# A change to a kernel

A Trainium2 kernel in raw Bass. Each change is traced through the code before it is run; then its result is given, and at the end why.

## The inputs

From the reference program:

~~~python
kernel_name = 'mk_flamingo_gated_d2_seqx_r4_555cb6'
~~~

The reference program's inputs, by name, type and shape:

~~~text
x: float32 [1, 2048, 256]
ctx_768: float32 [1, 1601, 192]
g_xattn: float32 [2]
g_ffn: float32 [2]
L0_xattn_Wq: float32 [256, 256]
L0_xattn_bq: float32 [256]
L0_xattn_Wkv: float32 [512, 192]
L0_xattn_bkv: float32 [512]
L0_xattn_Wo: float32 [256, 256]
L0_xattn_bo: float32 [256]
L0_ffn_gate_w: float32 [8, 256]
L0_ffn_shared_gate: float32 [512, 256]
L0_ffn_shared_up: float32 [512, 256]
L0_ffn_shared_down: float32 [256, 512]
L0_ffn_r_gate: float32 [8, 512, 256]
L0_ffn_r_up: float32 [8, 512, 256]
L0_ffn_r_down: float32 [8, 256, 512]
L1_xattn_Wq: float32 [256, 256]
L1_xattn_bq: float32 [256]
L1_xattn_Wk: float32 [192, 256]
L1_xattn_bk: float32 [256]
L1_xattn_Wv: float32 [192, 256]
L1_xattn_bv: float32 [256]
L1_xattn_W1: float32 [256, 512]
L1_xattn_b1: float32 [512]
L1_xattn_W2: float32 [512, 256]
L1_xattn_b2: float32 [256]
L1_ffn_Wg: float32 [256, 8]
L1_ffn_bg: float32 [8]
L1_ffn_W1: float32 [8, 256, 512]
L1_ffn_b1: float32 [8, 512]
L1_ffn_W2: float32 [8, 512, 256]
L1_ffn_b2: float32 [8, 256]
L1_ffn_gamma: float32 [256]
L1_ffn_beta: float32 [256]
~~~

## The kernel

This version passes the check below. Parts that the changes do not touch are left out, as marked.

~~~python
from contextlib import ExitStack
import concourse.bass as bass
from concourse import mybir
F32 = mybir.dt.float32
BF16 = mybir.dt.bfloat16
I32 = mybir.dt.int32
U32 = mybir.dt.uint32
ALU = mybir.AluOpType
ACT = mybir.ActivationFunctionType
AX = mybir.AxisListType
P = 128
S, D = 2048, 256
M, C = 1601, 192
H, DH = 16, 16
# ... lines 15 to 17 left out
SCALE = 1.0 / DH ** 0.5
NT = S // P
KD = D // P
NC = -(-M // P)
MP = NC * P
CH = C // 2
QB = 512
NB = S // QB
TB = QB // P
HG = 4
NG = H // HG
KB = MP // 4
KLAST = M - 3 * KB
VW = 32
ROWS = 6 * DH
# ... lines 33 to 38 stand in the diff
MW = (M - 1) // 4 + 1
SAFE = 40.0
KSLOT = [0, 1, 2, 0, 1, 0]
QSLOT = [0, 1, 2, 1, 2, 2]
RUNS = [(0, 0, 0, 3), (3, 0, 1, 2), (5, 0, 2, 1)]
NL = 2 * (S // P) // 4
# ... lines 45 to 53 left out
def build(nc, a, out):
    ctx = ExitStack()
    with ctx:
        def sb(name, shape, dt=F32):
            return ctx.enter_context(nc.sbuf_tensor(name, shape, dt))
        layers = [Layer(0), Layer(1)]
        k_img = [nc.dram_tensor(f"k_img{l}", [3, DH, H, MP], BF16).ap() for l in range(2)]
        q_img = [nc.dram_tensor(f"q_img{l}", [3, DH, H, S], BF16).ap() for l in range(2)]
# ... lines 62 to 79 left out
        tops = sb("tops", [1, 4])
        unsafe = sb("unsafe", [P, 1], I32)
        iota8 = sb("iota8", [P, E])
        iota_tile = sb("iota_tile", [P, 48])
        gates = sb("gates", [P, 4])
        tgate = sb("tgate", [P, 4])
        wqkv = sb("wqkv", [P, 4, 2 * D])
        wq = wqkv[:, 0, :].rearrange("p (k d) -> p k d", d=D)
# ... lines 88 to 94 stand in the diff
        b2 = sb("b2", [P, 2, D])
        rw = sb("rw", [P, KD, E])
        rb = sb("rb", [P, E])
        stats = sb("stats", [P, 2 * TB, 6])
        mv = sb("mv", [P, 2 * TB, 2])
        var_e = sb("var_e", [P, 2 * TB])
# ... lines 101 to 105 left out
        arena = sb("arena", [P, 28672])
        work = sb("work", [P, 5632])
        def view(region, at, shape, dt=F32):
            n = 1
            for s in shape:
                n *= s
            words = n if dt != BF16 else n // 2
            v = region[:, at:at + words]
            if dt != F32:
                v = v.bitcast(dt)
            if len(shape) == 2:
                v = v.rearrange("p (a b) -> p a b", b=shape[1])
            elif len(shape) == 3:
                v = v.rearrange("p (a b c) -> p a b c", b=shape[1], c=shape[2])
            return v, at + words
        q2, at = view(arena, 0, [H, QB], BF16)
        k2, at = view(arena, at, [H, MP], BF16)
        v_aug, at = view(arena, at, [NC, H, VW])
        PROBS = at
        probs, at = [None] * RING, PROBS
        for i in range(4):
            probs[i], at = view(arena, at, [2, QB])
        for i in range(2):
# ... lines 129 to 139 stand in the diff
                part[i][j], at = view(work, at, [KD, QB], BF16)
        rest, at = view(work, at, [KD, QB])
        squares, at = view(work, at, [2, KD, QB], BF16)
        at = 0
        top_neg = work[:, 0:NT]
        max_full = work[0:NT, NT:NT + P]
        max_rest = work[0:NT, NT + P:NT + 2 * P]
        max_parts = [work[0:NT, NT + (4 + i) * P // 2:NT + (5 + i) * P // 2].bitcast(BF16) for i in range(SHIFT)]
        pv_sb, at = view(work, at, [QB])
        sums, at = view(work, at, [QB])
        o_norm, at = view(work, at, [2, QB])
        oT, at = view(work, at, [KD, QB])
        hidT, at = view(work, at, [4, QB])
        y_tmp, at = view(work, at, [2 * D])
        G = KD * F
        g_shared, at = view(arena, 0, [KD, F])
        u_shared, at = view(arena, at, [KD, F])
        d_shared, at = view(arena, at, [4, D])
        w_gate, w_up, w_down, at = [None] * 2, None, None, 3 * G
        w_gate[0], at = view(arena, at, [E, KD, F])
        w_up, at = view(arena, at, [E, KD, F])
        w_down, end_down = view(arena, at, [E, 4, D])
        DOWN_KEPT = (PROBS - at) // (4 * D)
        w_gate[1], at = view(arena, 4 * G, [E, KD, F])
        eb2, at = view(arena, at, [E, D])
        sh_hT, at = view(arena, PROBS, [4, QB])
        sh_act, at = view(arena, at, [2, QB])
        sh_y, at = view(arena, at, [2, D])
        squares1 = [view(arena, end_down, [KD, KB], BF16)[0],
                    view(w1[:, :, :].rearrange("p k n -> p (k n)"), 0, [KD, KB], BF16)[0]]
        got = [view(arena, i * PROBS, [NT, D])[0] for i in range(2)]
        flat = lambda t: t.rearrange("p a b -> p (a b)")
        halves = lambda t: [t[:, k, :] for k in range(KD)]
        rxT = [[halves(t) for t in (hidT[:, 0:KD, :], hidT[:, KD:2 * KD, :], w1[:, :, :],
                                    flat(w2[:, :, :]).rearrange("p (k q) -> p k q", q=QB))],
               [[view(arena, PROBS + 4 * 2 * QB, [QB])[0], y_tmp]] * NB]
        at = 0
# ... lines 177 to 188 left out
        for i in range(2):
            w_now[i][0], _ = view(arena, i * G, [KD, F])
        w_now[0][1], _ = view(arena, 2 * G, [KD, F])
        w_now[1][1], at = view(work, at, [KD, F])
        at = 2 * KD * QB
# ... lines 194 to 199 left out
        full1[1], _ = view(work, 0, [KD, KB])
        rest1, _ = view(work, KD * QB, [KD, KB])
# ... lines 202 to 218 left out
        ps = ctx.enter_context(nc.psum_tensor("ps", [P, 8, 512], F32))
        sems = {}
        def sem(name):
            if name not in sems:
                sems[name] = nc.alloc_semaphore(name)
            return sems[name]
# ... lines 225 to 228 left out
        class Chain:
            def __init__(self, eng, name):
                self.eng, self.sem, self.n = eng, sem(name), 0
            def __call__(self, ins):
                self.n += 1
                ins.then_inc(self.sem, 1)
                self.eng.wait_ge(self.sem, self.n)
# ... lines 236 to 245 left out
        s_wk, s_wv, s_wq, s_kin = ([keep(f"{w}_in{l}") for l in range(2)] for w in ("wk", "wv", "wq", "k2"))
# ... lines 247 to 255 left out
        def project_k(l, ko, n, bank):
            for ki in range(2):
                last = nc.tensor.matmul(ps[:, bank, 0:KB], wk[0:CH + ki, ki, ko * P:(ko + 1) * P],
                                        ctxT[0:CH + ki, ki, n * KB:(n + 1) * KB], start=(ki == 0), stop=(ki == 1))
            return last
        def norm_sums(out, sq, c):
# ... lines 262 to 267 left out
        def store_parts(eng, img, parts, cols, rev, done):
            for j in range(3):
                eng.dma_start(img[2 - j if rev else j].rearrange("(k e) h s -> (e h) k s", k=KD)[:, :, cols],
                              parts[j]).then_inc(done, 16)
        def load_k2(eng, l, g, done):
            rows = k_img[l].rearrange("j d h s -> (j d) h s")
            for i, kj, _, n in RUNS:
                eng.dma_start(k2[i * DH:(i + n) * DH, HG * g:HG * g + HG, :],
                              rows[kj * DH:(kj + n) * DH, HG * g:HG * g + HG, :]).then_inc(done, 16)
        def load_wq(eng, l):
            for k in range(KD):
                eng.dma_start(wq[:, k, :], a[f"wq{l}"][k * P:(k + 1) * P, :]).then_inc(s_wq[l], 16)
            eng.dma_start(bq[:, :], a[f"bq{l}"]).then_inc(s_wq[l], 16)
# ... lines 281 to 286 left out
        def copy_v(c, bank):
            return nc.scalar.activation(v_aug[:, c, :, 0:DH], ps[:, bank, 0:D].rearrange("p (h d) -> p h d", d=DH),
                                        ACT.Copy)
        def pad_v(chain):
            chain(nc.gpsimd.memset(v_aug[:, :, :, DH:VW], 0.0))
            chain(nc.gpsimd.memset(v_aug[:, 0:NC - 1, :, DH:DH + 1], 1.0))
            chain(nc.gpsimd.memset(v_aug[0:M - (NC - 1) * P, NC - 1, :, DH:DH + 1], 1.0))
# ... lines 294 to 311 left out
        def consts_pool(pool):
            chain = Chain(pool, "const_chain")
# ... lines 314 to 328 left out
        def norm_rows(step, src, dst, n=TB):
            for t in range(n):
                last = nc.vector.bn_stats(stats[:, t, :], src(t))
# ... lines 332 to 335 left out
            step(nc.vector.tensor_scalar(var_e[:, 0:n], mv[:, 0:n, 1], EPS, None, ALU.add))
            nc.vector.tensor_scalar(var_h[:, 0:n], var_e[:, 0:n], -0.5, None, ALU.mult)
            step(nc.vector.tensor_scalar(half_bits[:, 0:n], var_e[:, 0:n].bitcast(I32), 1, None,
                                         ALU.logical_shift_right))
            step(nc.vector.tensor_scalar(root_bits[:, 0:n], half_bits[:, 0:n], -1.0, float(0x5F3759DF), ALU.mult,
                                         ALU.add))
            for _ in range(3):
                step(nc.vector.tensor_tensor(newton[:, 0:n], rstd[:, 0:n], rstd[:, 0:n], ALU.mult))
                step(nc.vector.tensor_tensor(newton[:, 0:n], newton[:, 0:n], var_h[:, 0:n], ALU.mult))
                step(nc.vector.scalar_tensor_tensor(out=rstd[:, 0:n], in0=newton[:, 0:n], scalar=1.5,
                                                    in1=rstd[:, 0:n], op0=ALU.add, op1=ALU.mult))
            for t in range(n):
                last = nc.vector.tensor_scalar(dst(t), src(t), mv[:, t, 0:1], rstd[:, t:t + 1], ALU.subtract,
                                               ALU.mult)
            return last
        def layer(L):
            l = L.n
# ... lines 353 to 363 stand in the diff
            s_rw = sem(f"router_in{l}")
            items = [("k", n) for n in range(4)] if l == 0 else []
# ... lines 366 to 371 stand in the diff
                for i, _, qj, n in RUNS:
                    eng.dma_start(q2[i * DH:(i + n) * DH, HG * g:HG * g + HG, :],
                                  rows[qj * DH:(qj + n) * DH, HG * g:HG * g + HG, cols]
                                  ).then_inc(done or s_q2[g], 16)
                eng.dma_start(q2[ROWS:ROWS + SHIFT, HG * g:HG * g + HG, :],
                              shift_dram[l][:, HG * g:HG * g + HG, cols]).then_inc(done or s_q2[g], 16)
            with nc.Block() as block:
                @block.sync
                def _(sp):
                    def store(n):
# ... lines 382 to 389 stand in the diff
                            sp.dma_start(x[:, b * TB:(b + 1) * TB, :], src[:, b * TB:(b + 1) * TB, :]).then_inc(s_x[b], 16)
                        load_x(0)
                        load_x(1)
                        load_wk(sp, 0)
                        for i, cols in enumerate([slice(0, 2 * KB), slice(2 * KB, M)]):
# ... lines 395 to 415 left out
                    for i in range(2):
                        sp.dma_start(b2[:, i, :], spread(a[f"bo{l}"], D)).then_inc(s_w, 16)
                    sp.dma_start(rw[:, :, :], a[f"rw{l}"].rearrange("(k p) n -> p k n", p=P)).then_inc(s_rw, 16)
                    if l == 1:
                        sp.dma_start(rb[:, :], spread(a["rb1"], E)).then_inc(s_rw, 16)
# ... lines 421 to 433 stand in the diff
                    sp.wait_ge(s_w, 16 * (5 if L.mlp else 3))
                @block.scalar
                def _(act):
                    def turned(b):
                        act.wait_ge(s_xt, b + 1)
                        nc.scalar.activation(xnT[b % 2], ps[:, 0:2, :], ACT.Copy).then_inc(s_xtc, 1)
                    def item(n):
# ... lines 441 to 460 stand in the diff
                            copy_v(c, vbank[c]).then_inc(s_va, 1)
                    if l == 0:
                        item(0)
# ... lines 464 to 483 stand in the diff
                    turned(3)
                    item(Q0 + 2)
                    item(Q0 + 3)
                    if l == 0:
                        values(range(7, NC))
# ... lines 489 to 491 left out
                def _(pe):
# ... lines 493 to 500 left out
                                                           xn[:, b * TB + t, k * P:(k + 1) * P], ident[:, :])
                        last.then_inc(s_xt, 1)
                    def item(n):
                        kind, b = items[n]
                        if kind == "k":
# ... lines 506 to 514 stand in the diff
                            else:
                                for ki in range(KD):
                                    last = nc.tensor.matmul(ps[:, bank, :], wq[:, ki, ko * P:(ko + 1) * P],
# ... lines 518 to 524 stand in the diff
                        for c in cs:
                            if c >= 3:
                                pe.wait_ge(s_va, c - 2)
                            project_v(c, vbank[c]).then_inc(s_v, 1)
                    if l == 0:
                        pe.wait_ge(s_wk[0], 48)
                        pe.wait_ge(s_pads, 1)
                        item(0)
                        item(1)
                        item(2)
                        pe.wait_ge(s_wv[0], 48)
                        pe.wait_ge(s_head, 1)
# ... lines 537 to 547 stand in the diff
                        item(4)
                        pe.wait_ge(s_xtc, 2)
                        values(range(4, 7))
                        pe.wait_ge(s_va, 6)
                    else:
                        transpose_block(0)
                        transpose_block(1)
                        pe.wait_ge(s_wq[1], 48)
                        item(0)
                    transpose_block(2)
                    norm(Q0)
                    item(Q0 + 1)
                    transpose_block(3)
                    norm(Q0 + 1)
                    item(Q0 + 2)
                    item(Q0 + 3)
                    norm(Q0 + 2)
# ... lines 565 to 567 left out
                    norm(Q0 + 3)
# ... lines 569 to 576 left out
                def _(dve):
                    chain = Chain(dve, f"prep_chain{l}")
                    def norm_half(i):
                        if l == 0:
                            for b in range(2):
                                dve.wait_ge(s_x[2 * i + b], 16)
# ... lines 583 to 592 stand in the diff
                        nc.vector.tensor_tensor(part[i][2][:, :, 0:w], rest[:, :, 0:w], part[i][1][:, :, 0:w],
                                                ALU.subtract).then_inc(s_sp, 1)
                        dve.wait_ge(s_sp, n + 1)
                    if l == 0:
                        consts_dve()
                        norm_half(0)
                        item(0)
                        dve.wait_ge(s_id, 1)
                        chain(nc.vector.tensor_reduce(head_sum[:, :], ident[:, :].rearrange("p (a h) -> p h a", h=H),
                                                      AX.X, ALU.add))
# ... lines 603 to 610 stand in the diff
                    if l == 0:
                        dve.wait_ge(s_set, 3)
                        chain(nc.vector.tensor_reduce(norms[0][0:KC, 0:4], ps[0:KC, 2, 0:16 * H]
                                                      .rearrange("p (n x) -> p n x", n=4), AX.X, ALU.max))
                    chain(nc.vector.tensor_reduce(norms[l][:, 4:8], ps[:, 2, 16 * H:32 * H]
                                                  .rearrange("p (n x) -> p n x", n=4), AX.X, ALU.max))
                    nc.vector.tensor_reduce(top2[:, :], norms[l][:, :].rearrange("p (a b) -> p a b", a=2), AX.X,
                                            ALU.max).then_inc(s_top, 1)
                    dve.wait_ge(s_turn, 1)
# ... lines 620 to 639 stand in the diff
            s_m1, s_m2, s_m3 = [sem(f"max_part{l}_{i}") for i in range(3)]
            s_re, s_ku = sem(f"q2_again{l}"), sem(f"k2_for_max{l}")
            q_head = q2.rearrange("p h s -> p (h s)")[:, 0:S]
            def keys_in(eng, groups):
                for g in groups:
                    if l == 1 and g == 0:
                        eng.wait_ge(s_kin[1], 64)
                    else:
                        eng.wait_ge(s_k2[g], 48 if g else 64)
            with nc.Block() as block:
                def asked(eng):
                    return eng.If(eng.value_load(unsafe[0:1, 0:1], min_val=0, max_val=1) > 0)
# ... lines 652 to 659 stand in the diff
                        def load_head(h):
                            for i, _, qj, n in RUNS:
                                sp.dma_start(q_head[i * DH:(i + n) * DH, :],
                                             q_img[l].rearrange("r d h s -> (r d) h s")
                                             [qj * DH:(qj + n) * DH, bass.ds(h, 1), :]
                                             .rearrange("p a s -> p (a s)")).then_inc(s_hq, 16)
# ... lines 666 to 679 left out
                def _(pe):
# ... lines 681 to 702 left out
                def _(dve):
                    with asked(dve):
                        def head(h, first):
# ... lines 706 to 716 left out
                            nc.vector.tensor_tensor(max_rest, max_full, max_parts[0], ALU.subtract).then_inc(s_m2, 1)
# ... lines 718 to 720 left out
                            nc.vector.tensor_tensor(max_parts[2], max_rest, max_parts[1], ALU.subtract
# ... lines 722 to 725 left out
            s_qk, s_exp, s_pv, s_u = sem(f"scores{l}"), sem(f"exps{l}"), sem(f"pv{l}"), sem(f"pv_copied{l}")
# ... lines 727 to 729 left out
            s_on, s_oc = sem(f"o_normed{l}"), [sem(f"oT_in{l}_{i}") for i in range(2)]
            s_xup = [sem(f"x_updated{l}_{i}") for i in range(2)]
# ... lines 732 to 735 left out
            s_mx, s_ex, s_send, s_xs = (sem(f"tops{l}"), sem(f"top_exp{l}"), sem(f"rows_sent{l}"),
# ... lines 737 to 741 left out
            s_kr, s_km, s_kl, s_kd = (sem(f"k1_rest{l}"), sem(f"k1_mid{l}"), sem(f"k1_low{l}"),
                                      [sem(f"k1_parts_out{l}_{i}") for i in range(2)])
# ... lines 744 to 748 left out
            def load_gate(eng, e):
                src = a["rg"] if l == 0 else a["ew1"]
                eng.dma_start(w_gate[l][:, e, :, :], src[e].rearrange("(k p) n -> p k n", p=P)).then_inc(s_e, 16)
# ... lines 752 to 755 left out
            def load_down(eng, e):
                src = a["rd"] if l == 0 else a["ew2"]
                eng.dma_start(w_down[:, e, :, :], src[e].rearrange("(k p) n -> p k n", p=P)).then_inc(s_e, 16)
            with nc.Block() as block:
                @block.tensor
                def _(pe):
                    def scores(b, w):
# ... lines 763 to 767 left out
                        for half in range(2):
# ... lines 769 to 771 left out
                            if not (b == 0 and u < SB):
                                pe.wait_ge(s_exp, b * STEPS + last_read + 1)
# ... lines 774 to 781 left out
                    def weigh(b, w):
                        g, c = divmod(w, NC)
                        pe.wait_ge(s_exp, b * STEPS + 2 * w + 2)
# ... lines 785 to 805 left out
                    def output(b, pair, half, n):
# ... lines 807 to 810 left out
                        src, ks = (hidT, 4) if L.mlp else (oT, KD)
                        t = 2 * pair + half
                        for k in range(ks):
                            last = nc.tensor.matmul(ps[:, 7, half * D:(half + 1) * D], src[:, k, t * P:(t + 1) * P],
# ... lines 815 to 896 left out
                    def k_item(n):
                        for ko in range(KD):
                            if n:
                                pe.wait_ge(s_kh, (n - 1) * KD + ko + 1)
                            project_k(1, ko, n, (7, 5)[ko]).then_inc(s_kp, 1)
                    def k_norm(n):
                        pe.wait_ge(s_ks, KD * (n + 1))
                        norm_sums(ps[:, 3, n * 4 * H:(n + 1) * 4 * H], squares1[n % 2], KC).then_inc(s_kn, 1)
# ... lines 905 to 942 left out
                            k_norm(n - 1)
                        k_norm(3)
                @block.scalar
                def _(act):
                    for b in range(NB):
                        for u in range(STEPS):
                            w, half = divmod(u, 2)
                            buf = 2 * (u % SB)
                            act.wait_ge(s_qk, b * STEPS + u + 1)
# ... lines 952 to 958 stand in the diff
                            nc.scalar.activation(rxT[l][NB - 1][k], ps[:, 5 + k, :], ACT.Copy).then_inc(s_rc, 1)
                    def shared_act(b, f):
                        n = 4 * b + f
                        act.wait_ge(s_sg, n + 1)
                        if n >= 2:
# ... lines 964 to 970 left out
                        nc.scalar.activation(sh_hT[:, f, :], ps[:, 2 * (n % 2) + 1, :], ACT.Copy).then_inc(s_sa, 1)
                    def shared_out(b):
                        for t in range(TB):
# ... lines 974 to 977 left out
                            nc.scalar.activation(sh_y[:, n % 2, :], ps[:, (7, 4)[n % 2], 0:D], ACT.Identity,
                                                 scale=tgate[:, 2:3]).then_inc(s_sy, 1)
                    def k_item(n):
                        for ko in range(KD):
                            act.wait_ge(s_kp, n * KD + ko + 1)
                            if n >= 2 and ko == 0:
                                act.wait_ge(s_kl, n - 1)
                                act.wait_ge(s_kd[n % 2], 48)
                            src = ps[:, (7, 5)[ko], 0:KB]
                            nc.scalar.activation(full1[n % 2][:, ko, :], src, ACT.Copy).then_inc(s_kf, 1)
                            if n >= 2 and ko == 0:
                                act.wait_ge(s_kn, n - 1)
                            nc.scalar.activation(squares1[n % 2][:, ko, :], src, ACT.Square).then_inc(s_ks, 1)
                            nc.scalar.activation(part1[n % 2][0][:, ko, :], src, ACT.Copy).then_inc(s_kh, 1)
                    if l == 1:
                        last_turn()
                        act.wait_ge(s_mx, NB)
                        nc.scalar.activation(wts[:, 0, :], wts[:, 2, :], ACT.Exp).then_inc(s_ex, 1)
                    else:
# ... lines 997 to 1007 left out
                        nc.scalar.activation(wts[:, 0, :], mx[:, :, 0], ACT.Exp, scale=-1.0).then_inc(s_ex, 1)
# ... lines 1009 to 1016 left out
                def _(dve):
                    tg = tgate[:, l:l + 1]
                    chain = Chain(dve, f"route_chain{l}")
                    def step(_):
                        dve.drain()
                    def group(b, g):
# ... lines 1023 to 1032 left out
                        nc.vector.tensor_tensor(o_norm[:, g % 2, :], pv_sb, sums, ALU.mult).then_inc(s_on, 1)
                        dve.drain()
                    def tail(b, now, first_group=None):
                        group(now, NG - 1)
                        k = 0
                        if L.mlp:
                            for f in range(4):
                                dve.wait_ge(s_full7, use(b, k))
                                nc.vector.tensor_scalar(hidT[:, f, :], ps[:, 7, :], b1[:, f:f + 1], 0.0,
                                                        ALU.add, ALU.max).then_inc(s_read7, 1)
                                k += 1
                        for pair in range(2):
                            dve.wait_ge(s_full7, use(b, k))
                            nc.vector.tensor_tensor(y_tmp.rearrange("p (t d) -> p t d", d=D),
                                                    ps[:, 7, :].rearrange("p (t d) -> p t d", d=D), b2[:, :, :],
                                                    ALU.add).then_inc(s_read7, 1)
                            dve.wait_ge(s_read7, use(b, k))
                            rows = x[:, now * TB + 2 * pair:now * TB + 2 * pair + 2, :]
                            nc.vector.scalar_tensor_tensor(out=rows, in0=y_tmp.rearrange("p (t d) -> p t d", d=D),
                                                           scalar=tg, in1=rows, op0=ALU.mult,
                                                           op1=ALU.add).then_inc(s_xup[pair], 1)
# ... lines 1054 to 1060 left out
                    def turned(b):
                        for k in range(KD):
                            dve.wait_ge(s_full7, use(b + 1, NO + k))
                            nc.vector.tensor_copy(rxT[l][b][k], ps[:, 7, :]).then_inc(s_read7, 1)
                    def route(b):
                        ts = range(b * TB, (b + 1) * TB)
                        rows = slice(b * TB, (b + 1) * TB)
# ... lines 1068 to 1074 left out
                        else:
                            last = nc.vector.tensor_tensor(lg[:, rows, :], got_logits,
                                                           rb[:, :].unsqueeze(1).broadcast_to([P, TB, E]), ALU.add)
# ... lines 1078 to 1086 left out
                        if l == 1:
                            nc.vector.tensor_copy(xt[:, rows, D + 1], ix[:, rows, 0])
                            nc.vector.tensor_tensor(wts[:, 2, rows], mx[:, rows, 1], mx[:, rows, 0], ALU.subtract)
# ... lines 1090 to 1098 left out
                    for b in range(NB):
# ... lines 1100 to 1104 left out
                        if b:
                            turned(b - 1)
# ... lines 1107 to 1111 left out
                    chain(nc.vector.tensor_scalar(wts[:, 1, :], wts[:, 0, :], 1.0, None, ALU.add))
                    chain(nc.vector.reciprocal(wts[:, 2, :], wts[:, 1, :]))
                    if l == 1:
                        chain(nc.vector.tensor_tensor(wts[:, 1, :], wts[:, 0, :], wts[:, 2, :], ALU.mult))
                    else:
                        for t in range(NT):
                            last = nc.vector.tensor_scalar(xn[:, t, :], xn[:, t, :], wts[:, 2, t:t + 1], None, ALU.mult)
# ... lines 1119 to 1125 left out
                    while step_ < T:
                        nc.vector.tensor_copy(scan[1 - i][:, 0:step_, :], scan[i][:, 0:step_, :])
                        chain(nc.vector.tensor_tensor(scan[1 - i][:, step_:T, :], scan[i][:, step_:T, :],
                                                      scan[i][:, 0:T - step_, :], ALU.add))
                        i, step_ = 1 - i, 2 * step_
                    incl, other = scan[i], scan[1 - i]
                    chain(nc.vector.tensor_scalar(padi[:, 0, :], incl[:, T - 1, :], float(P - 1), None, ALU.add))
# ... lines 1133 to 1137 left out
                    while step_ < E:
                        nc.vector.tensor_copy(ends[1 - j][:, 0:step_], ends[j][:, 0:step_])
                        chain(nc.vector.tensor_tensor(ends[1 - j][:, step_:E], ends[j][:, step_:E],
                                                      ends[j][:, 0:E - step_], ALU.add))
                        j, step_ = 1 - j, 2 * step_
                    end = ends[j]
                    chain(nc.vector.tensor_tensor(padc[:, 1, :], end[:, :], padc[:, 0, :], ALU.subtract))
                    chain(nc.vector.tensor_tensor(other[:, 0:T, :], incl[:, 0:T, :], tot[:, 0:T, :], ALU.subtract))
                    chain(nc.vector.tensor_tensor(incl[:, 0:T, :], before, other[:, 0:T, :], ALU.add))
                    chain(nc.vector.tensor_tensor(other[:, 0:T, :], incl[:, 0:T, :],
                                                  padc[:, 1, :].unsqueeze(1).broadcast_to([P, T, E]), ALU.add))
                    chain(nc.vector.tensor_tensor(incl[:, 0:T, :], other[:, 0:T, :], oh[:, 0:T, :], ALU.mult))
                    chain(nc.vector.tensor_reduce(slotf[:, 0:T], incl[:, 0:T, :], AX.X, ALU.add))
# ... lines 1151 to 1153 left out
                    for e in range(E - 1):
                        chain(nc.vector.scalar_tensor_tensor(out=tv, in0=iota_tile[:, 0:NTL], scalar=end[:, e:e + 1],
                                                             in1=tv, op0=ALU.is_ge, op1=ALU.add))
                    chain(nc.vector.tensor_copy(tile_e[:, :], tilef[:, :]))
                    def shared_hidden(b, f):
# ... lines 1159 to 1162 left out
                        nc.vector.tensor_tensor(sh_hT[:, f, :], sh_act[:, n % 2, :], ps[:, 2 * (n % 2) + 1, :], ALU.mult
                                                ).then_inc(s_hm, 1)
                    if l == 0:
                        for b in range(GP, NB):
                            for f in range(4):
                                shared_hidden(b, f)
                            for t in range(TB):
                                n = TB * b + t
                                dve.wait_ge(s_sd, n + 1)
                                nc.vector.scalar_tensor_tensor(out=x[:, n, :], in0=ps[:, (7, 4)[n % 2], 0:D],
                                                               scalar=tgate[:, 2:3], in1=x[:, n, :], op0=ALU.mult,
                                                               op1=ALU.add).then_inc(s_sy, 1)
                        for n in range(4):
                            dve.wait_ge(s_kh, KD * (n + 1))
                            nc.vector.tensor_tensor(rest1, full1[n % 2], part1[n % 2][0], ALU.subtract
# ... lines 1178 to 1181 left out
                            nc.vector.tensor_tensor(part1[n % 2][2], rest1, part1[n % 2][1], ALU.subtract
# ... lines 1183 to 1189 left out
                def _(sp):
# ... lines 1191 to 1198 left out
                                         o_norm[j * VW:j * VW + DH, g % 2, :]).then_inc(s_oc[g % 2], 16)
                    def over_group(g):
                        if l == 0 and g < 3:
                            src, dst = a[("sg", "su", "sd")[g]], (g_shared, u_shared, d_shared)[g]
                            sp.dma_start(dst, src.rearrange("(k p) n -> p k n", p=P)).then_inc(s_se, 16)
# ... lines 1204 to 1211 stand in the diff
                    n = L.tiles + 1
                    sp.dma_start(list_x[l].rearrange("(t p) d -> p t d", p=P),
                                 zero[:, :].unsqueeze(1).broadcast_to([P, n, DX])).then_inc(s_fill, 16)
                    for b in range(NB):
                        if b:
                            gather_heads(b - 1, NG - 1)
                        for g in range(NG):
                            sp.wait_ge(s_qk, b * STEPS + 2 * NC * (g + 1))
                            if b < NB - 1:
                                load_q2(sp, (b + 1) * QB, g)
# ... lines 1222 to 1227 left out
                    if l == 0:
# ... lines 1229 to 1241 left out
                        for n in range(4):
                            sp.wait_ge(s_kl, n + 1)
                            store_parts(sp, k_img[1], part1[n % 2], slice(n * KB, (n + 1) * KB), False, s_kd[n % 2])
                        sp.wait_ge(s_wk[1], 48)
                        sp.wait_ge(s_wv[1], 48)
                        sp.wait_ge(s_wq[1], 48)
# ... lines 1248 to 1259 left out
                def _(pool):
                    if l == 0:
                        for b in range(GP):
                            for f in range(4):
                                n = 4 * b + f
                                pool.wait_ge(s_sa, n + 1)
                                nc.gpsimd.tensor_tensor(sh_hT[:, f, :], sh_hT[:, f, :], sh_act[:, n % 2, :], ALU.mult
                                                        ).then_inc(s_hm, 1)
                            for t in range(TB):
                                n = TB * b + t
                                pool.wait_ge(s_sy, n + 1)
                                nc.gpsimd.tensor_tensor(x[:, n, :], x[:, n, :], sh_y[:, n % 2, :], ALU.add
# ... lines 1272 to 1281 left out
            s_ld = [sem(f"rows_in{l}_{i}") for i in range(2)]
            s_st = [sem(f"rows_out{l}_{i}") for i in range(2)]
# ... lines 1284 to 1288 left out
            s_back = [sem(f"rows_back{l}_{b}") for b in range(NB)]
            s_o, s_xf = sem(f"out{l}"), sem(f"x_final{l}")
            s_v, s_va = sem(f"next_v_projected{l}"), sem(f"next_v_copied{l}")
            with nc.Block() as block:
                @block.sync
                def _(sp):
# ... lines 1295 to 1306 left out
                    for b in range(NB):
                        for k in range(L.top):
                            sp.dma_start(got[k][:, b * TB:(b + 1) * TB, :],
                                         y_tok[l][k * S + b * QB:k * S + (b + 1) * QB, :]
# ... lines 1311 to 1323 left out
                def _(pe):
# ... lines 1325 to 1373 left out
                def _(act):
                    def copy_gate(i):
# ... lines 1376 to 1378 left out
                        nc.scalar.activation(w_now[i % 2][0].rearrange("p k n -> p (k n)"),
                                             w_gate[l][:, bass.ds(e, 1), :, :].rearrange("p a k n -> p (a k n)"),
                                             ACT.Copy).then_inc(s_wg, 1)
# ... lines 1382 to 1402 left out
                def _(dve):
# ... lines 1404 to 1407 left out
                    def place(i):
# ... lines 1409 to 1414 left out
                        else:
                            nc.vector.tensor_scalar(dest_f[:, j:j + 1], first, tilef[:, i:i + 1], float(S),
                                                    ALU.not_equal, ALU.mult).then_inc(s_df, 1)
                            dve.wait_ge(s_df, i + 1)
                            nc.vector.tensor_tensor(dest[:, j:j + 1], dest_f[:, j:j + 1], token, ALU.add
                                                    ).then_inc(s_de, 1)
                    def hidden(i):
                        if l == 0:
# ... lines 1423 to 1425 left out
                            nc.vector.tensor_tensor(hT[i % 2], act_g[i % 2], ps[:, 3 + 2 * (i % 2), :]
                                                    .rearrange("p (f n) -> p f n", n=P), ALU.mult).then_inc(s_h, 1)
                        else:
# ... lines 1429 to 1432 left out
                            nc.vector.tensor_tensor(act_g[i % 2], ps[:, 2 + 2 * (i % 2), :]
                                                    .rearrange("p (f n) -> p f n", n=P),
                                                    eb1[:, bass.ds(e, 1), :].rearrange("p a f -> p (a f)").unsqueeze(2)
                                                    .broadcast_to([P, 4, P]), ALU.add).then_inc(s_ga, 1)
# ... lines 1437 to 1443 left out
                    def finish(i):
# ... lines 1445 to 1451 left out
                        else:
                            nc.vector.tensor_tensor(rows_out[i % 2], ps[:, 6 + i % 2, 0:D],
                                                    eb2[:, bass.ds(e, 1), :].rearrange("p a n -> p (a n)"), ALU.add
# ... lines 1455 to 1476 left out
                    chain = Chain(dve, f"back_chain{l}")
                    if l == 1:
                        nc.vector.tensor_scalar(gamma, gamma, tg, None, ALU.mult)
                        chain(nc.vector.tensor_scalar(beta, beta, tg, None, ALU.mult))
                    for b in range(NB):
                        ts = slice(b * TB, (b + 1) * TB)
                        dve.wait_ge(s_back[b], 16 * L.top)
                        if l == 0:
                            chain(nc.vector.scalar_tensor_tensor(
                                out=x[:, ts, :].rearrange("p t d -> p (t d)"),
                                in0=got[0][:, ts, :].rearrange("p t d -> p (t d)"), scalar=tg,
                                in1=x[:, ts, :].rearrange("p t d -> p (t d)"), op0=ALU.mult, op1=ALU.add))
                            chain(norm_rows(chain, lambda t: x[:, b * TB + t, :], lambda t: xn[:, b * TB + t, :]))
                            continue
                        for t in range(b * TB, (b + 1) * TB):
                            last = nc.vector.scalar_tensor_tensor(out=xn[:, t, :], in0=got[0][:, t, :],
                                                                  scalar=wts[:, 2, t:t + 1], in1=xn[:, t, :],
                                                                  op0=ALU.mult, op1=ALU.add)
                        chain(last)
                        for t in range(b * TB, (b + 1) * TB):
                            last = nc.vector.scalar_tensor_tensor(out=got[0][:, t, :], in0=got[1][:, t, :],
                                                                  scalar=wts[:, 1, t:t + 1], in1=xn[:, t, :],
                                                                  op0=ALU.mult, op1=ALU.add)
# ... lines 1500 to 1503 left out
                        chain(nc.vector.tensor_tensor(got[0][:, ts, :], got[0][:, ts, :], gb, ALU.mult))
                        chain(nc.vector.tensor_tensor(x[:, ts, :], x[:, ts, :], bb, ALU.add))
                        nc.vector.tensor_tensor(x[:, ts, :], x[:, ts, :], got[0][:, ts, :], ALU.add).then_inc(s_xf, 1)
                @block.gpsimd
                def _(pool):
# ... lines 1509 to 1516 left out
                    if l == 0:
                        ones_row(pool, 2)
                        pad_v(Chain(pool, "v_pad_chain1"))
# ... lines 1520 to 1522 left out
def layout(inputs, np):
    t = {k: np.asarray(v) for k, v in inputs.items()}
# ... lines 1525 to 1546 left out
def kernel(**inputs):
# ... lines 1548 to 1551 left out
    arrays = {f"in_{k}": v for k, v in layout(inputs, np).items()}
    aps = {k[3:]: nc.dram_tensor(k, v.shape, mybir.dt.from_np(v.dtype), kind="ExternalInput").ap()
           for k, v in arrays.items()}
    out = nc.dram_tensor("out_x", (1, S, D), F32, kind="ExternalOutput").ap()
# ... lines 1556 to 1558 left out
~~~

## The check

Each version is built for the chip and then run in the instruction-level simulator with its race detector on. The run must end, and the outputs must be finite and agree with the reference within bounds. A version can fail by a data race, a semaphore race, a deadlock, NaN or inf, wrong values, a read of memory that it has not written, or a refusal by the build. The simulator fills memory that was never written with NaN and refuses most reads of bytes that still belong to an earlier tile. The race detector takes semaphore waits and drains, with what follows from them, as order. Queue order serves between TensorE's matmuls and transposes, except in the row-tile case below; on another engine it does not order a compute instruction's write after an earlier compute instruction's read, whatever the distance. It also counts as data races, when nothing orders them, two engines on one PSUM bank and 32-partition quadrant, reads included; two matmuls from different row tiles of one tiling mode into one bank and quadrant; and two Pool instructions in which different Q7 cores both read or both write the same 16 partitions, the cores being counted from each operand's start partition. A wait on an engine's compute instruction covers its earlier compute instructions. Most reads of SBUF or PSUM bytes last written under another tensor's name are refused, padding included.

## Change 1, to the kernel above

~~~diff
--- before.py
+++ after.py
@@ -33,6 +33,7 @@
 SHIFT = 3
 STEPS = NG * NC * 2
 SB = 3
+PARTS = 3
 RING = 6
 LAG = 2
 KC = KB // 4
@@ -88,7 +89,6 @@
         wk = wqkv[0:CH + 1, 1, :].rearrange("p (k d) -> p k d", d=D)
         wv = wqkv[0:CH + 1, 2, :].rearrange("p (k d) -> p k d", d=D)
         bq = sb("bq", [P, KD])
-        bqs = sb("bqs", [P, KD])
         w1 = sb("w1", [P, KD, 2 * D])
         b1 = sb("b1", [P, 4])
         w2 = sb("w2", [P, 4, D])
@@ -129,11 +129,11 @@
             probs[4 + i] = wqkv[:, 2 * i:2 * i + 2, :]
         at = PROBS
         xnT = [None, None]
-        full = [None, None]
         for i in range(2):
             xnT[i], at = view(arena, at, [KD, QB])
-            full[i], at = view(arena, at, [KD, QB])
-        part = [[None] * 3, [None] * 3]
+        part = [[None] * 3 for _ in range(PARTS)]
+        for j in range(3):
+            part[2][j], at = view(arena, at, [KD, QB], BF16)
         at = 0
         for i in range(2):
             for j in range(3):
@@ -353,11 +353,10 @@
             NTL, T = L.tiles, L.slots
             s_w, s_xn, s_rs, s_m1p = sem(f"attn_weights{l}"), sem(f"xn{l}"), sem(f"rest{l}"), sem(f"mid_parts{l}")
             s_xt, s_xtc = sem(f"xn_transposed{l}"), sem(f"xnT_copied{l}")
-            s_pr, s_full, s_hi, s_sp = (sem(f"projected{l}"), sem(f"full{l}"), sem(f"high_parts{l}"),
-                                        sem(f"split{l}"))
-            s_po = [sem(f"parts_stored{l}_{i}") for i in range(2)]
+            s_pr, s_hi, s_sp = sem(f"projected{l}"), sem(f"high_parts{l}"), sem(f"split{l}")
+            s_po = [sem(f"parts_stored{l}_{i}") for i in range(PARTS)]
             s_v, s_va, s_vz = sem(f"v_projected{l}"), sem(f"v_copied{l}"), sem(f"v_padded{l}")
-            s_bqs, s_sq, s_nrm = sem(f"bq_scaled{l}"), sem(f"squared{l}"), sem(f"norm_sums{l}")
+            s_sq, s_nrm = sem(f"squared{l}"), sem(f"norm_sums{l}")
             s_top, s_turn = sem(f"norm_top{l}"), sem(f"norm_turned{l}")
             s_k2, s_q2 = [sem(f"k2_in{l}_{g}") for g in range(NG)], [sem(f"q2_in{l}_{g}") for g in range(NG)]
             s_ctx = [sem(f"ctx_in{l}_{i}") for i in range(2)]
@@ -366,6 +365,7 @@
             Q0 = len(items)
             items += [("q", b) for b in range(NB)]
             width = lambda n: KB if items[n][0] == "k" else QB
+            stored = lambda i, n: 48 * len(range(i, n, PARTS))
             def load_q2(eng, at, g, done=None):
                 cols = bass.ds(at, QB)
                 rows = q_img[l].rearrange("r d h s -> (r d) h s")
@@ -382,8 +382,9 @@
                         kind, b = items[n]
                         w = width(n)
                         sp.wait_ge(s_sp, n + 1)
-                        store_parts(sp, (k_img if kind == "k" else q_img)[l], [part[n % 2][j][:, :, 0:w] for j in range(3)],
-                                    slice(b * w, (b + 1) * w), kind == "q", s_po[n % 2])
+                        store_parts(sp, (k_img if kind == "k" else q_img)[l],
+                                    [part[n % PARTS][j][:, :, 0:w] for j in range(3)],
+                                    slice(b * w, (b + 1) * w), kind == "q", s_po[n % PARTS])
                     if l == 0:
                         src = a["x"].rearrange("o (t p) d -> p (o t) d", p=P)
                         def load_x(b):
@@ -421,13 +422,13 @@
                     for n in range(Q0):
                         store(n)
                     if l == 0:
-                        for i in range(2):
-                            sp.wait_ge(s_po[i], 96)
+                        for i in range(PARTS):
+                            sp.wait_ge(s_po[i], stored(i, Q0))
                         load_k2(sp, 0, 0, s_k2[0])
                         sp.wait_ge(s_sz, 32)
                     store(Q0)
                     store(Q0 + 1)
-                    sp.wait_ge(s_po[0], 24 * Q0 + 48)
+                    sp.wait_ge(s_po[Q0 % PARTS], stored(Q0 % PARTS, Q0 + 1))
                     load_q2(sp, 0, 0)
                     store(Q0 + 2)
                     store(Q0 + 3)
@@ -441,20 +442,19 @@
                         kind, b = items[n]
                         w = width(n)
                         if n >= 2:
-                            act.wait_ge(s_sp, n - 1)
-                            act.wait_ge(s_sq, n - 1)
-                            act.wait_ge(s_po[n % 2], 48 * (n // 2))
+                            act.wait_ge(s_nrm, n - 1)
+                        if n >= PARTS:
+                            act.wait_ge(s_po[n % PARTS], stored(n % PARTS, n))
                         for k in range(KD):
                             act.wait_ge(s_pr, KD * n + k + 1)
                             src = ps[:, 4 + 2 * (n % 2) + k, 0:w]
+                            square, high = squares[:, n % 2, k, 0:w], part[n % PARTS][0][:, k, 0:w]
                             if kind == "k":
-                                nc.scalar.activation(full[n % 2][:, k, 0:w], src, ACT.Copy).then_inc(s_full, 1)
-                                nc.scalar.activation(part[n % 2][0][:, k, 0:w], src, ACT.Copy).then_inc(s_hi, 1)
+                                nc.scalar.activation(square, src, ACT.Square).then_inc(s_sq, 1)
+                                nc.scalar.activation(high, src, ACT.Copy).then_inc(s_hi, 1)
                             else:
-                                nc.scalar.activation(full[n % 2][:, k, 0:w], src, ACT.Identity,
-                                                     bias=bqs[:, k:k + 1], scale=SCALE).then_inc(s_full, 1)
-                                nc.scalar.activation(part[n % 2][0][:, k, 0:w], src, ACT.Identity,
-                                                     bias=bqs[:, k:k + 1], scale=SCALE).then_inc(s_hi, 1)
+                                nc.scalar.activation(square, src, ACT.Square, bias=bq[:, k:k + 1]).then_inc(s_sq, 1)
+                                nc.scalar.activation(high, src, ACT.Identity, bias=bq[:, k:k + 1]).then_inc(s_hi, 1)
                     def values(cs):
                         for c in cs:
                             act.wait_ge(s_v, c + 1)
@@ -464,20 +464,16 @@
                         item(1)
                         item(2)
                         values(range(0, 4))
+                        item(3)
                         turned(0)
+                        turned(1)
                         act.wait_ge(s_wq[l], 48)
-                        nc.scalar.activation(bqs[:, :], bq[:, :], ACT.Copy, scale=SCALE).then_inc(s_bqs, 1)
-                        item(3)
-                        turned(1)
-                        act.wait_ge(s_bqs, 1)
                         item(4)
                         values(range(4, 7))
                     else:
-                        act.wait_ge(s_wq[l], 48)
-                        nc.scalar.activation(bqs[:, :], bq[:, :], ACT.Copy, scale=SCALE).then_inc(s_bqs, 1)
                         turned(0)
                         turned(1)
-                        act.wait_ge(s_bqs, 1)
+                        act.wait_ge(s_wq[l], 48)
                         item(0)
                     turned(2)
                     item(Q0 + 1)
@@ -506,9 +502,9 @@
                             pe.wait_ge(s_ctx[b // 2], 32)
                         else:
                             pe.wait_ge(s_xtc, b + 1)
+                        if n >= 2:
+                            pe.wait_ge(s_rs, n - 1)
                         for ko in range(KD):
-                            if n >= 2:
-                                pe.wait_ge(s_hi, KD * (n - 2) + ko + 1)
                             bank = 4 + 2 * (n % 2) + ko
                             if kind == "k":
                                 last = project_k(0, ko, b, bank)
@@ -518,7 +514,7 @@
                                                             xnT[b % 2][:, ki, :], start=(ki == 0), stop=(ki == KD - 1))
                             last.then_inc(s_pr, 1)
                     def norm(n):
-                        pe.wait_ge(s_sq, n + 1)
+                        pe.wait_ge(s_sq, KD * (n + 1))
                         at = (4 - Q0 + n) * 4 * H
                         norm_sums(ps[:, 2, at:at + 4 * H], squares[:, n % 2, :, :], width(n) // 4).then_inc(s_nrm, 1)
                     def values(cs):
@@ -537,11 +533,11 @@
                         norm(0)
                         norm(1)
                         values(range(0, 4))
+                        item(3)
+                        norm(2)
                         pe.wait_ge(s_id, 1)
                         pe.wait_ge(s_va, 3)
                         transpose_block(0)
-                        norm(2)
-                        item(3)
                         transpose_block(1)
                         norm(3)
                         pe.wait_ge(s_wq[0], 48)
@@ -583,10 +579,18 @@
                         norm_rows(chain, lambda t: x[:, i * 2 * TB + t, :], lambda t: xn[:, i * 2 * TB + t, :], 2 * TB
                                   ).then_inc(s_xn, 1)
                     def item(n):
-                        i, w = n % 2, width(n)
+                        i, w = n % PARTS, width(n)
+                        at = 4 + 2 * (n % 2)
                         dve.wait_ge(s_hi, KD * (n + 1))
-                        nc.vector.tensor_tensor(rest[:, :, 0:w], full[i][:, :, 0:w], part[i][0][:, :, 0:w],
-                                                ALU.subtract).then_inc(s_rs, 1)
+                        if items[n][0] == "k":
+                            last = nc.vector.tensor_tensor(rest[:, :, 0:w], ps[:, at:at + KD, 0:w],
+                                                           part[i][0][:, :, 0:w], ALU.subtract)
+                        else:
+                            for k in range(KD):
+                                last = nc.vector.scalar_tensor_tensor(out=rest[:, k, :], in0=ps[:, at + k, :],
+                                                                      scalar=bq[:, k:k + 1], in1=part[i][0][:, k, :],
+                                                                      op0=ALU.add, op1=ALU.subtract)
+                        last.then_inc(s_rs, 1)
                         dve.wait_ge(s_rs, n + 1)
                         nc.vector.tensor_copy(part[i][1][:, :, 0:w], rest[:, :, 0:w]).then_inc(s_m1p, 1)
                         dve.wait_ge(s_m1p, n + 1)
@@ -603,8 +607,9 @@
                         nc.vector.tensor_copy(head_rows[:, :], head_sum[:, :]).then_inc(s_head, 1)
                         item(1)
                         item(2)
+                        item(3)
                         norm_half(1)
-                        item(3)
+                        dve.wait_ge(s_wq[0], 48)
                     for n in range(Q0, len(items)):
                         item(n)
                     dve.wait_ge(s_nrm, len(items))
@@ -620,20 +625,13 @@
                     chain(nc.vector.tensor_reduce(tops[0:1, 0:2], ps[0:1, 4, 0:2 * P].rearrange("p (a b) -> p a b", a=2),
                                                   AX.X, ALU.max))
                     chain(nc.vector.tensor_tensor(tops[0:1, 2:3], tops[0:1, 0:1], tops[0:1, 1:2], ALU.mult))
-                    chain(nc.vector.tensor_scalar(unsafe[0:1, :], tops[0:1, 2:3], SAFE * SAFE, None, ALU.is_gt))
+                    chain(nc.vector.tensor_scalar(unsafe[0:1, :], tops[0:1, 2:3], SAFE * SAFE / SCALE ** 2, None, ALU.is_gt))
                 @block.gpsimd
                 def _(pool):
                     if l == 0:
                         ones_row(pool)
                         consts_pool(pool)
-                    for n in range(len(items)):
-                        if n >= 2:
-                            pool.wait_ge(s_nrm, n - 1)
-                        pool.wait_ge(s_full, KD * (n + 1))
-                        nc.gpsimd.tensor_tensor(squares[:, n % 2, :, 0:width(n)], full[n % 2][:, :, 0:width(n)],
-                                                full[n % 2][:, :, 0:width(n)], ALU.mult).then_inc(s_sq, 1)
-                        if l == 0 and n == 0:
-                            pad_v(Chain(pool, "v_pad_chain"))
+                        pad_v(Chain(pool, "v_pad_chain"))
             s_hq, s_ms, s_mm, s_mt, s_mc, s_mo, s_md = (
                 sem(f"head_q{l}"), sem(f"max_scores{l}"), sem(f"max_taken{l}"), sem(f"max_turned{l}"),
                 sem(f"max_copied{l}"), sem(f"max_split{l}"), sem(f"shift_stored{l}"))
@@ -652,8 +650,8 @@
                 @block.sync
                 def _(sp):
                     with asked(sp):
-                        for i in range(2):
-                            sp.wait_ge(s_po[i], 24 * Q0 + 96)
+                        for i in range(PARTS):
+                            sp.wait_ge(s_po[i], stored(i, len(items)))
                         for g in range(1, NG):
                             load_k2(sp, l, g, s_ku)
                         sp.wait_ge(s_q2[0], 16 * 4)
@@ -952,7 +950,7 @@
                             if half == 0 and b * NG * NC + w >= RING // 2:
                                 act.wait_ge(s_pv, b * NG * NC + w - RING // 2 + 1)
                             nc.scalar.activation(probs[(b * STEPS + u) % RING], ps[:, buf:buf + 2, :],
-                                                 ACT.Exp).then_inc(s_exp, 1)
+                                                 ACT.Exp, scale=SCALE).then_inc(s_exp, 1)
                     def last_turn():
                         act.wait_ge(s_rt, 1)
                         for k in range(KD):
@@ -1204,8 +1202,8 @@
                         elif l == 1 and g < 3:
                             for e in ((0, 1, 2), (3, 4, 5), (6, 7))[g]:
                                 load_gate(sp, e)
-                    for i in range(2):
-                        sp.wait_ge(s_po[i], 24 * Q0 + 96)
+                    for i in range(PARTS):
+                        sp.wait_ge(s_po[i], stored(i, len(items)))
                     for g in range(1, NG):
                         load_q2(sp, 0, g)
                         load_k2(sp, l, g, s_k2[g])
~~~

### Trace

1. Hunks in order.
 - `PARTS = 3` is added, and the tensor `bqs` goes.
 - `full` goes. `part` gets a third entry whose three BF16 tiles follow `xnT` in `arena`.
 - Semaphores: `s_full` and `s_bqs` go, and `s_po` has three members. `stored(i, n)` gives the counts.
 - sp: `store` uses `n % PARTS`, and its waits follow `stored`.
 - Act: `item` writes `squares` and `part[..][0]` straight from PSUM banks 4 to 7, unscaled. `item(3)` moves before `turned(0)`.
 - PE: bank reuse waits on `s_rs`, `norm` waits for `KD * (n + 1)` squares, and `item(3)`, `norm(2)` move up.
 - DVE: `item` reads PSUM directly and adds `bq`. `item(3)` moves before `norm_half(1)`, and the `unsafe` threshold changes.
 - Pool: the squares loop goes and `pad_v` stays.
 - Three later `s_po` waits change in form, and the attention `Exp` gets `scale=SCALE`.

2. Scale algebra. Scores were (SCALE·q)·k and are now q·k, with `ACT.Exp, scale=SCALE` applied after the shift row is added. The shift is measured from the same unscaled images, so exp(SCALE·(s − max)) agrees. The norm product grows by 1/SCALE², and the threshold is `SAFE * SAFE / SCALE ** 2`. Values agree.

3. Space. `q2` takes 16·512/2 = 4096 words, `k2` takes 16·1664/2 = 13312, `v_aug` takes 13·16·32 = 6656. PROBS = 24064. `xnT[0]` is PROBS+0..1024, `xnT[1]` +1024..2048, and `part[2]` has three tiles of 512 words at +2048..3584. The end is 27648, under 28672. It fits.

4. PSUM reuse. Could PE overwrite a bank that Act or DVE still reads? PE item n waits `s_rs` ≥ n−1, which is DVE's subtraction of item n−2. That subtraction waits `s_hi` ≥ KD·(n−1), and Act issues both activations of each k before that count, so the wait covers the squares too. For n=2 the value is 1, for n=5 it is 4, for n=7 it is 6. Act and DVE never read one bank together, since DVE waits for both k of the item and Act's next item uses the other pair. Each DVE instruction has one PSUM tensor input, which is legal. Closed.

5. `squares`. Act item n waits `s_nrm` ≥ n−1, so norm(n−2) is complete. PE's norm(n) waits `s_sq` ≥ 2(n+1). Both increments come from Act, in number KD per item. Closed.

6. Part reuse. Item 3 waits `s_po[0]` ≥ `stored(0, 3)` = 48 (item 0); item 6 waits 96 (items 0 and 3); item 7 waits `s_po[1]` ≥ 96 (items 1 and 4). Each store is three DMAs of 16, that is 48. Before reloading, sp waits `stored(i, 4)`: 96, 48, 48. Totals at the end are 144, 144, 96 in layer 0 and 96, 48, 48 in layer 1. DVE's writes of tiles 1 and 2 follow Act through `s_hi`. Closed.

7. Deadlock, layer 0. PE runs items 0, 1, 2, norms 0, 1, values 0 to 3, then item 3 with `s_rs` ≥ 2. DVE item 1 needs only `s_id` and `s_hi` 4. Act item 3 needs `s_nrm` 2 and `s_po[0]` 48, and store(0) needs `s_sp` 1. Act then takes `turned(0)`, which PE's `transpose_block(0)` feeds from the already finished `norm_half(0)`. Item 4 needs `s_nrm` 3, given by norm(2); item 5 needs 4, given by norm(3). Blocks 2 and 3 need `norm_half(1)`, which follows DVE item 3. No cycle appears in the printed lines. The sp lines between the context loads and the stores are left out, as is `vbank`.

8. `bq`. DVE waits `s_wq[0]` directly in layer 0. In layer 1 it reads `bq` after `s_hi`, and Act waited `s_wq[1]` ≥ 48 before its q items. Closed.

9. Who next writes the bytes of `part[2]`? `probs[i], at = view(arena, at, [2, QB])` gives 1024 words each, so `probs[2]` is PROBS+2048..3072 and `probs[3]` is +3072..4096. Both overlap `part[2]`. In the old layout this region held `xnT` and `full`, which only compute engines touched in this phase. Now `store` reads it by DMA, signalled on `s_po[2]`.

10. Layer 1, Q0 = 0. Item 2 lands in `part[2]`. sp issues store(0), store(1), waits `s_po[0]` ≥ 48, then `load_q2(sp, 0, 0)`, store(2), store(3), and its last wait is `s_w`, which counts weight loads. Nothing there waits for `s_po[2]`. The Block end may bring the engines together, but no printed wait makes it cover a DMA; the Trainium skill's DMA page says that only the full completion semaphore shows that a DMA is done, and issue order does not.

11. Does a later wait cover it? In the max block, the waits stand under `with asked(sp)`, so they are skipped when `unsafe` is 0. In the attention block sp does wait `stored(i, len(items))`, but Act does not follow sp there. Act's step b=0, u=2 waits `s_qk` ≥ 3, has w=1 so the `s_pv` wait (w ≥ 3) is not taken, and writes `probs[2]`. The scores of group 0 need group 0 of `q2` and `k2`. In layer 1 `s_q2[0]` was raised by loads issued before store(2). The first load behind the new waits is group 1, which raises `s_q2[1]`, and group 1 scores begin at w = 13.

12. Could a left-out PE line in `scores` wait on `s_po`? Lines 763 to 767 and 769 to 771 are left out. The diff changes every printed `s_po` wait to the new counts and touches nothing in `scores`, so a hidden wait of that kind is improbable, though it cannot be excluded from print.

13. The work-resident parts are a contrast. `part[0][0]` shares `work` 0..512 with `pv_sb`, which DVE writes after group 0 has been weighed. With `LAG = 2`, PE has by then plausibly issued group 1 scores, behind `s_q2[1]` and so behind the `s_po` waits. That chain reaches `pv_sb` at w ≈ 12 but does not reach `probs[2]` at w = 1.

14. Layer 0 has the same shape: item 5 is the last user of `part[2]`. Its store is issued before `load_q2` of group 0, yet sp waits only `s_po[1]` there (item 4). Hence `s_po[2]` = 96 is also unwaited before Act's write at u=2, and layer 0 meets the overlap first.

15. Weighing. Values, space, PSUM and the semaphore counts close, and no hang is seen. What remains is Act's write of `probs[2]` and `probs[3]` against the DMA read of `part[2]`, with no printed semaphore path between them. The write may come later in time, so the values would probably survive, but the race detector needs an order. The forecast is a data race in `arena`, met at the first attention steps of layer 0.

Verdict before the run: it fails with a data race (chance of passing: 22 in 100).

### Result

The version failed with a data race.

~~~text
RaceCondition: Single-core race (core 0)
WRITE(arena) without proper synchronization with prior op READ(arena) that updates parts_stored1_2 to 16, but this WRITE only waited on parts_stored1_2 >= 0 since its last clear or decrement (96 increments before that are not counted). The prior op is SDMA packets on HWDGE queue of SP (qSPDynamicHW) engines 0,1,2,3,4,5,6,7,8,9,10,11,12,13,14,15 (#287 on engine 0).
Prior Instruction I-11607 :  SP DMACopy wait:S[split1]>=3 out=[dt.bfloat16@q_img1_set+1049600:[[2048, 128], [262144, 2], [1, 512]]] in=[dt.bfloat16@arena_set+52224:[[57344, 128], [512, 2], [1, 512]]] queue=qSPDynamicHW mode=Copy oob_is_err=True cce_op=AluOpType.bypass single_packet=False ant_dge_precooked=True  update:S[parts_stored1_2]+=16
Current Instruction I-17362 : ACT Activation wait:S[scores1]>=3 out=[dt.float32@arena_set+26112:[[28672, 128], [1, 1024]]] in=[dt.float32@ps_set+2048:[[4096, 128], [1, 1024]], 0, 0.25, 0] func=ActivationFunctionType.Exp  update:S[exps1]++1
~~~

## Trying a fix

Step 10 found this. `parts_stored1_2` is `s_po[2]` of layer 1; the prior line's BF16 offset 52224 is word 26112, PROBS+2048, the start of `part[2][0]`. The current line's offset 26112 is `probs[2]`, written behind `scores1` ≥ 3 only. Act needs the full count.

~~~diff
--- before.py
+++ after.py
@@ -943,4 +943,5 @@
                 @block.scalar
                 def _(act):
+                    act.wait_ge(s_po[2], stored(2, len(items)))
                     for b in range(NB):
                         for u in range(STEPS):
~~~

Act now waits for 96 in layer 0 and 48 in layer 1, the full totals of `s_po[2]`, before any `probs` write. Those stores are issued in an earlier block and depend on nothing in attention, so no cycle arises, and no space changes. `part[0]` and `part[1]` in `work` keep their path through the group 1 loads, which likely precedes the write of `pv_sb`. The remaining risk is a second race there or in a left-out line. Chance of passing: 88 in 100.

The patched version passed the check.

The run confirms that Act's full wait on `s_po[2]` orders the pair; the patched version was not run on a chip. The patch cures the fault and keeps the whole change. It orders a little more than it must: u = 0 and u = 1 write only `probs[0]` and `probs[1]`, clear of `part[2]`, yet wait too, in both layers. The path claimed for `pv_sb` rests on left-out lines, as "likely" says; no other place shows a need for mending.

## Why change 1 failed

The deciding rule, in the message, is that a write over bytes that a DMA reads needs an order after that DMA; the Trainium skill's DMA page names the full completion semaphore as the order that a kernel author has.

Before the change, the part tiles that `store` reads lay only in `work`, apart from the ring. A chip could be harmed: a late DMA read would put exponentials into `q_img1`. Whether the timing ever allows that was not run.

The trace in hindsight. The real cause was reached. Steps 9 to 11 decided it.

Step 14 is false: "Layer 0 has the same shape". There item 5's store precedes `load_q2` of group 0 on the same SP queue. In layer 1, item 2's store follows it. Within one ring a later packet's write comes after an earlier packet's read, which likely orders layer 0; PE's `s_q2` wait is left out. "layer 0 meets the overlap first" is false too, as is step 15's "first attention steps of layer 0": the message names layer 1.

Step 12 guessed about left-out lines of `scores`; the failing run settles that no wait there covers the pair in layer 1. Step 13's "plausibly issued" order is also a guess. Step 7's freedom from deadlock rested partly on left-out lines; the patched version ran to its end. Step 1 miscounts: after the Pool hunk the diff changes two `s_po` waits, one in the max block and one in the attention block, not three.

To carry over. When a DMA-read staging buffer moves into a region that a later phase overwrites, find for each layer the completion wait that the first overwriting engine inherits. If it is a wait on loads, check whether they were issued before or after the store, and whether they run on the same rings.
